# A change to a kernel

A Trainium2 kernel in raw Bass. Each change is traced through the code before it is run; then its result is given, and at the end why.

## The inputs

From the reference program:

~~~python
kernel_name = 'mk_prb_d1_jaxref_r2_8f5741'
~~~

The reference program's inputs, by name, type and shape:

~~~text
L0_attn_x: float32 [2, 4096, 512]
L0_attn_qkv_weight: float32 [1536, 512]
L0_attn_proj_weight: float32 [512, 512]
L0_attn_proj_bias: float32 [512]
L0_ffn_enc_w: float32 [512, 1024]
L0_ffn_enc_b: float32 [1024]
L0_ffn_s2c_w: float32 [1024, 64]
L0_ffn_s2c_b: float32 [64]
L0_ffn_r_w1: float32 [64, 64]
L0_ffn_r_b1: float32 [64]
L0_ffn_r_w2: float32 [64, 8]
L0_ffn_r_b2: float32 [8]
L0_ffn_e_w1: float32 [8, 64, 512]
L0_ffn_e_b1: float32 [8, 512]
L0_ffn_e_w2: float32 [8, 512, 64]
L0_ffn_e_b2: float32 [8, 64]
L0_ffn_c2s_w: float32 [64, 1024]
L0_ffn_c2s_b: float32 [1024]
L0_ffn_dec_w: float32 [1024, 512]
L0_ffn_dec_b: float32 [512]
L0_ffn_ln_g: float32 [512]
L0_ffn_ln_b: float32 [512]
~~~

## The kernel

This version passes the check below. Parts that the changes do not touch are left out, as marked.

~~~python
from contextlib import ExitStack
import concourse.bass as bass
from concourse import mybir
ALU = mybir.AluOpType
ACT = mybir.ActivationFunctionType
AX = mybir.AxisListType
F32 = mybir.dt.float32
F32R = mybir.dt.float32r
I32 = mybir.dt.int32
P = 128
BATCH, SEQ, DIM = 2, 4096, 512
TOK = BATCH * SEQ
BLK = 512
NB = TOK // BLK
NT = BLK // P
TT = TOK // P
KC = DIM // P
HID = 1024
HC = HID // P
MOE = 64
NE = 8
EH = 512
EC = EH // P
NJ = NE * EC
HEADS, HD = 32, 16
HG = P // HD
# ... lines 27 to 35 stand in the diff
SMALL = P + NE + P
KV_ORDER = (14, 15, 8, 9, 10, 11, 12, 13, 0, 1, 2, 3, 4, 5, 6, 7)
def wait(eng, sem, value):
    if value > 0:
        eng.wait_ge(sem, value)
def f32(ap):
    return ap.bitcast(F32)
# ... lines 43 to 48 left out
        return self[name]
class Memory(dict):
    def __init__(self, nc):
        super().__init__()
        self.nc, self.placed, self.floor = nc, [], (nc.sbuf_base + 31) // 32 * 32
    def put(self, stages, name, shape, dt=F32):
# ... lines 55 to 67 stand in the diff
        return at
    def split(self, stages, name, shape):
        self.put(stages, name + "_h", shape, F32R)
        at = self.put(stages, name + "_l", shape, F32R)
        self[name + "_raw"] = self.nc.alloc_sbuf_tensor_at(name + "_raw", list(shape), F32, offset=at)
def pass3(pe, out, w_hi, w_lo, x_hi, x_lo, start, stop):
# ... lines 74 to 76 left out
def place(nc):
    m = Memory(nc)
    put, split = m.put, m.split
# ... lines 80 to 97 left out
    put("CcD", "c2s", [P, HID], F32R)
# ... lines 99 to 109 left out
    split("A", "enc", [P, KC, HID])
# ... lines 111 to 133 left out
        put("A", n, [NJ, P], F32R)
    put("A", "b2t", [P, NE])
    for i in range(2):
        put("A", f"e1_raw{i}", [P, EH])
        put("A", f"e2_raw{i}", [P, EC, MOE])
        put("A", f"es{i}", [P, 2 * EH + 2], F32R)
# ... lines 140 to 146 stand in the diff
        put("BC", n, [P, KC, P])
    for n in ("vth", "vtl"):
        put("BC", n, [P, KC, P], F32R)
    put("BC", "dent", [P, KC, HG])
    put("BC", "denth", [P, KC, HG], F32R)
    put("BC", "zerof", [P, KC * P])
    for n in ("prob", "first", "second", "scr", "pos"):
        put("B", n, [P, TT, NE])
    put("B", "picked", [P, TT, NE], F32R)
    for i in range(2):
        put("B", f"sc{i}", [P, TT + 32, NE])
    for n in ("m1", "m2", "s1", "s2"):
        put("B", n, [P, TT])
    put("AB", "w8", [P, NE])
    put("AB", "trif", [P, P])
    put("B", "tri", [P, P], F32R)
# ... lines 163 to 165 left out
    put("B", "cmp", [P, NE, BLK // 32])
    put("B", "nt", [P, NE])
    put("B", "prod", [P, NE, NE])
    put("B", "base", [P, NE])
    put("B", "late", [P, NS, NE])
    put("B", "lates", [P, NS])
    for i in range(4):
        put("Cc", f"wt{i}", [P, EW], F32R)
    for i in range(3):
        put("Cc", f"gt{i}", [P, NT, P])
        put("Cc", f"yo{i}", [P, NT, MOE])
    put("Cc", "ch", [P, 2, BLK], F32R)
    put("Cc", "cl", [P, 2, BLK], F32R)
# ... lines 179 to 189 stand in the diff
    put("D", "rateh", [P, 3, BLK], F32R)
    put("D", "ratel", [P, 3, BLK], F32R)
    put("D", "out", [P, NT, DIM])
    put("D", "q", [P, KC, BLK])
    put("D", "qh", [P, 2, BLK], F32R)
    put("D", "ql", [P, 2, BLK], F32R)
# ... lines 196 to 199 left out
    for n in ("ga", "gb"):
        put("D", n, [P, 2, NT, MOE])
    put("D", "half", [P, NT, MOE])
    put("D", "mo", [P, NT, 2, MOE])
# ... lines 204 to 207 left out
    at = 0
    for name, n in COLUMNS:
        m[name] = m["cols"][:, at:at + n]
        at += n
    return m
def front(nc, d, T, S):
    with ExitStack() as ctx:
        psum = [ctx.enter_context(nc.psum_tensor("A_" + n, [P, 512], F32)) for n in
# ... lines 216 to 222 left out
        def expert(e):
            es = T[f"es{e % 2}"]
            return (T[f"e1_raw{e % 2}"], T[f"e2_raw{e % 2}"], es,
                    es[:, EH:2 * EH].rearrange("p (j n) -> p j n", n=P))
        block = ctx.enter_context(nc.Block())
        @block.sync
        def _(sp):
# ... lines 230 to 234 left out
            def load_expert(e):
                if e >= 2:
                    sp.wait_ge(S["es_out"], 2 * (e - 2) + 2)
                sp.dma_start(T[f"e1_raw{e % 2}"][:, :], d["e_w1"][:, e * EH:(e + 1) * EH]).then_inc(S[f"e_in{e % 2}"], 16)
                sp.dma_start(T[f"e2_raw{e % 2}"][:, :, :], d["e_w2"][:, e * EC * MOE:(e + 1) * EC * MOE]
                             .rearrange("p (j n) -> p j n", n=MOE)).then_inc(S[f"e_in{e % 2}"], 16)
            def store_expert(e):
                raw1, raw2, es, es2 = expert(e)
                ew = d["ew"][e]
                sp.wait_ge(S["es_out"], 2 * e + 2)
                sp.dma_start(ew[:, E1A:E1A + EH], f32(es[:, 0:EH])).then_inc(S[f"es_stored{e % 2}"], 16)
                sp.dma_start(ew[0:MOE, E1B:E1B + EH], f32(es[0:MOE, 0:EH])).then_inc(S[f"es_stored{e % 2}"], 16)
                sp.dma_start(ew[:, E2:B2 + 2], f32(es[:, EH:2 * EH + 2])).then_inc(S[f"es_stored{e % 2}"], 16)
                sp.dma_start(ew[MOE + 2:P, E1B:E1B + EH], T["zt"][MOE + 2:P, :]).then_inc(S["rows_stored"], 16)
                for r, b1 in enumerate((T["b1h"], T["b1l"])):
                    sp.dma_start(ew[MOE + r, E1B:E1B + EH].rearrange("(j n) -> j n", n=P),
# ... lines 251 to 253 left out
            for c in range(KC):
                sp.dma_start(T["enc_raw"][:, c, :], d["enc_w"][:, c * HID:(c + 1) * HID]).then_inc(S[f"w_in{c}"], 16)
# ... lines 256 to 283 left out
        def _(pool):
# ... lines 285 to 293 left out
            def norm(i):
                pool.wait_ge(S["mv_out"], i * NT + NT)
                wait(pool, S["norm_out"], i * NT)
                pool.tensor_tensor(T["ve"][:, :], T["mv"][:, :, 1], T["eps"][:, :], ALU.add).then_inc(S["ve_out"], 1)
                pool.wait_ge(S["ve_out"], i + 1)
                pool.tensor_tensor(T["rs"][:, :], T["ve"][:, :], T["half_down"][:, :], ALU.pow).then_inc(S["rs_out"], 1)
            norm(0)
            norm(1)
            norm(2)
# ... lines 303 to 316 left out
            for i in range(3, NB):
                norm(i)
        @block.scalar
        def _(act):
            def turn(i, c):
# ... lines 322 to 325 left out
                act.activation(xs[i % 2][:, 0, c, :], bT[c % 2][:, :], ACT.Copy).then_inc(S["xh_out"], 1)
            def weights(n, c):
                act.activation(T[n + "_h"][:, c, :], T[n + "_raw"][:, c, :], ACT.Copy).then_inc(S["wh_out"], 1)
            def encode(i, m):
# ... lines 330 to 336 left out
                act.activation(T["sph"][:, n % 3, :], T["sp_t"][:, m % 2, :], ACT.Copy).then_inc(S["sph_out"], 1)
# ... lines 338 to 345 left out
            def router(i):
                act.wait_ge(S["rt1_done"], i + 1)
                wait(act, S["rhl_out"], i)
                act.activation(T["rh"][:, :], bR[:, :], ACT.Relu, bias=T["r_b1"]).then_inc(S["rh_out"], 1)
                act.wait_ge(S["ctok_out"], i + 1)
                act.activation(T["ctok"][:, i * NT:(i + 1) * NT, MOE:P], T["ctok"][:, i * NT:(i + 1) * NT, 0:MOE],
                               ACT.Copy).then_inc(S["ctok_twice"], 1)
# ... lines 353 to 357 left out
            act.activation(T["s2c"][:, :, 0:MOE], T["s2c_raw"][:, :, 0:MOE], ACT.Copy).then_inc(S["wh_out"], 1)
            act.wait_ge(S["cols_in"], 16)
            act.wait_ge(S["prepared"], 3)
            for i in range(NB):
                for m in range(HC):
# ... lines 363 to 367 left out
                    if i == 0 and m == 3:
                        act.wait_ge(S["b_done"], 2)
                        act.activation(T["b1h"][:, :], bC[0:NJ, 0:P], ACT.Copy).then_inc(S["b1h_out"], 1)
# ... lines 371 to 379 left out
                    if i >= 8 and m == 4:
# ... lines 381 to 384 left out
                        act.activation(es[:, 0:EH], raw1[:, :], ACT.Copy).then_inc(S["esh_out"], 1)
                        act.activation(es2[:, :, 0:MOE], raw2[:, :, :], ACT.Copy).then_inc(S["esh_out"], 1)
# ... lines 387 to 473 left out
        def _(dve):
            def stats(i, t):
                if t == 0:
                    dve.wait_ge(S[f"x_in{i % 2}"], 16 * (i // 2) + 16)
                dve.bn_stats(T["st"][:, t, :], x[i % 2][:, t, :]).then_inc(S["stat_out"], 1)
                if t == NT - 1:
                    dve.wait_ge(S["stat_out"], i * NT + NT)
                    dve.memset(T["held"][:, 0:1], 0.0)
                    for k in range(NT):
                        dve.bn_aggr(T["mv"][:, k, :], T["st"][:, k, :]).then_inc(S["mv_out"], 1)
            def norm(i, t):
                dve.wait_ge(S["rs_out"], i + 1)
                dve.wait_ge(S["mv_out"], i * NT + NT)
                dve.tensor_scalar(x[i % 2][:, t, :], x[i % 2][:, t, :], T["mv"][:, t, 0:1], T["rs"][:, t:t + 1],
                                  ALU.subtract, ALU.mult).then_inc(S["norm_out"], 1)
            def turn(i, c):
                dve.wait_ge(S["xh_out"], i * KC + c + 1)
                dve.tensor_tensor(xs[i % 2][:, 1, c, :], bT[c % 2][:, :], f32(xs[i % 2][:, 0, c, :]), ALU.subtract)\
                    .then_inc(S["xl_out"], 1)
            def weights(n, c, at):
                dve.wait_ge(S["wh_out"], at)
                dve.tensor_tensor(T[n + "_l"][:, c, :], T[n + "_raw"][:, c, :], f32(T[n + "_h"][:, c, :]), ALU.subtract)\
                    .then_inc(S["wl_out"], 1)
            def encode(i, m):
# ... lines 498 to 500 left out
                dve.tensor_tensor(T["spl"][:, n % 3, :], T["sp_t"][:, m % 2, :], f32(T["sph"][:, n % 3, :]), ALU.subtract)\
                    .then_inc(S["spl_out"], 1)
            def content(i):
# ... lines 504 to 507 left out
                dve.tensor_tensor(T["contl"][:, :], T["cont"][:, :], f32(T["conth"][:, :]), ALU.subtract)\
                    .then_inc(S["contl_out"], 1)
            def router(i):
# ... lines 511 to 514 left out
                dve.tensor_tensor(T["rhl"][:, :], T["rh"][:, :], f32(T["rhh"][:, :]), ALU.subtract)\
                    .then_inc(S["rhl_out"], 1)
                dve.wait_ge(S["ctr_done"], i + 1)
                dve.tensor_reduce(T["ctok"][:, i * NT:(i + 1) * NT, 0:MOE],
                                  bC[:, :].rearrange("p (t h c) -> p t c h", t=NT, h=2), AX.X, ALU.add)\
                    .then_inc(S["ctok_out"], 1)
            def logits(i):
                dve.wait_ge(S["logits_done"], i + 1)
                dve.tensor_tensor(T["lg"][:, i * NT:(i + 1) * NT, :],
                                  bL[:, 0:NT * NE].rearrange("p (t e) -> p t e", e=NE),
                                  T["r_b2"].unsqueeze(1).broadcast_to([P, NT, NE]), ALU.add).then_inc(S["lg_out"], 1)
# ... lines 526 to 528 left out
            for t in range(NT):
                stats(0, t)
            for t in range(NT):
                norm(0, t)
# ... lines 533 to 538 left out
            dve.tensor_tensor(T["s2c"][:, :, MOE:P], T["s2c_raw"][:, :, 0:MOE], f32(T["s2c"][:, :, 0:MOE]), ALU.subtract)\
                .then_inc(S["wl_out"], 1)
            for i in range(NB):
                for m in range(HC):
                    encode(i, m)
                    if i == 0 and m == 0:
# ... lines 545 to 549 left out
                        dve.tensor_tensor(T["r1l"][:, :], r_w1, f32(T["r1h"][:, :]), ALU.subtract)\
                            .then_inc(S["prepared"], 1)
                        dve.tensor_tensor(T["r2"][MOE:P, :], r_w2[MOE:P, :], f32(T["r2"][MOE:P, :]), ALU.subtract)\
                            .then_inc(S["prepared"], 1)
                    if i == 0 and m == 1:
                        for t in range(NT):
                            stats(1, t)
                    if i == 0 and m == 2:
                        dve.wait_ge(S["s2c_summed"], 1)
                        dve.scalar_tensor_tensor(out=T["s2c_b"][0:MOE, :], in0=bL[0:MOE, 0:1], scalar=0.5,
                                                 in1=T["s2c_b"][0:MOE, :], op0=ALU.mult, op1=ALU.add)
                        dve.tensor_scalar(T["s2c_b"][MOE:P, :], bL[MOE:P, 0:1], 0.5, None, ALU.mult)\
                            .then_inc(S["prepared"], 1)
                        for t in range(NT):
                            norm(1, t)
                    if i == 0 and m == 3:
                        dve.wait_ge(S["b1h_out"], 1)
                        dve.tensor_tensor(T["b1l"][:, :], bC[0:NJ, 0:P], f32(T["b1h"][:, :]), ALU.subtract)\
# ... lines 568 to 580 left out
                    if i + 2 < NB:
                        if m == 2:
                            stats(i + 2, 0)
                        if m == 3:
                            stats(i + 2, 1)
                        if m == 4:
                            stats(i + 2, 2)
                            stats(i + 2, 3)
                        if m >= 5:
                            for t in ((0,), (1, 2), (3,))[m - 5]:
                                norm(i + 2, t)
# ... lines 592 to 594 left out
                    if i >= 8 and m == 5:
# ... lines 596 to 600 left out
                        dve.tensor_tensor(es[MOE:P, 0:EH], raw1[MOE:P, :], f32(es[MOE:P, 0:EH]), ALU.subtract)\
                            .then_inc(S["es_out"], 1)
                        dve.tensor_copy(f32(es[:, 2 * EH:2 * EH + 2]), T["b2t"][:, e:e + 1].broadcast_to([P, 2]))
                        dve.tensor_tensor(es2[:, :, MOE:P], raw2[:, :, :], f32(es2[:, :, 0:MOE]), ALU.subtract)\
# ... lines 605 to 612 left out
def close_products(dve, T, S, k):
# ... lines 614 to 616 left out
    dve.tensor_tensor(num[:, :, :], total[:, :, 0:P], total[:, :, P:2 * P], ALU.add).then_inc(S["num_out"], 1)
# ... lines 618 to 621 left out
def close_denominators(dve, T, S, s, k):
# ... lines 623 to 630 left out
    for g in range(KC):
        a, z = g * HG, (g + 1) * HG
        dve.tensor_copy(den[:, g, a:z], f32(denth[:, g, :]))
        m = dve.tensor_tensor(den[:, g, 64 + a:64 + z], dent[:, g, :], f32(denth[:, g, :]), ALU.subtract)
    m.then_inc(S["den_out"], 1)
def turn_dve(dve, T, S, k, bank):
    dve.wait_ge(S["vth_out"], k + 1)
    dve.tensor_tensor(T["vtl"][:, :, :], bank[:, :].rearrange("p (g n) -> p g n", g=KC), f32(T["vth"][:, :, :]),
                      ALU.subtract).then_inc(S["vtl_out"], 1)
# ... lines 640 to 643 left out
def project_act(act, T, S, s, k, g, bank):
    act.wait_ge(S["m_done"], k * KC + g + 1)
    act.activation(T[f"mh{s}"][:, g, :], bank[:, :], ACT.Copy).then_inc(S["mh_out"], 1)
def project_dve(dve, T, S, s, k, g, bank):
    dve.wait_ge(S["mh_out"], k * KC + g + 1)
    dve.tensor_tensor(T[f"ml{s}"][:, g, :], bank[:, :], f32(T[f"mh{s}"][:, g, :]), ALU.subtract)\
# ... lines 650 to 655 left out
def turn_act(act, T, S, k, bank):
    act.wait_ge(S["vt_done"], k + 1)
    act.activation(T["vth"][:, :, :], bank[:, :].rearrange("p (g n) -> p g n", g=KC), ACT.Copy)\
        .then_inc(S["vth_out"], 1)
def dispatch_dve(dve, T, S):
# ... lines 661 to 672 left out
    dve.tensor_tensor(prob[:, :, :], lg[:, :, :], over(s1), ALU.subtract).then_inc(S["lgm_out"], 1)
    yield
    dve.wait_ge(S["exp_out"], 1)
    then(dve.tensor_reduce(s1[:, :], scr[:, :, :], AX.X, ALU.add))
# ... lines 677 to 681 left out
    earlier = T["w8"][:, :].unsqueeze(1).broadcast_to(wide)
# ... lines 683 to 690 left out
    then(dve.scalar_tensor_tensor(out=prob[:, :, :], in0=first[:, :, :], scalar=-2.0, in1=prob[:, :, :],
                                  op0=ALU.mult, op1=ALU.add))
# ... lines 693 to 695 left out
    dve.tensor_tensor(T["picked"][:, :, :], first[:, :, :], second[:, :, :], ALU.add).then_inc(S["picked_out"], 1)
    then(dve.tensor_tensor(s1[:, :], m1[:, :], m2[:, :], ALU.add))
# ... lines 698 to 704 left out
    for shift in (1, 2, 4, 8, 16, 32):
        then(dve.tensor_tensor(b[:, 32:32 + TT, :], a[:, 32:32 + TT, :], a[:, 32 - shift:32 + TT - shift, :], ALU.add))
# ... lines 707 to 711 left out
    then(dve.tensor_reduce(T["nt"][:, :], T["cmp"][:, :, :], AX.X, ALU.add))
    then(dve.tensor_tensor(T["prod"][:, :, :], T["nt"][:, :].unsqueeze(1).broadcast_to([P, NE, NE]), T["tri8"][:, :, :],
                           ALU.mult))
    then(dve.tensor_reduce(T["base"][:, :], T["prod"][:, :, :], AX.X, ALU.add))
    then(dve.tensor_tensor(T["late"][:, :, :], T["g512"][:, :].unsqueeze(2).broadcast_to([P, NS, NE]),
                           T["base"][:, :].unsqueeze(1).broadcast_to([P, NS, NE]), ALU.is_ge))
    then(dve.tensor_reduce(T["lates"][:, :], T["late"][:, :, :], AX.X, ALU.add))
    dve.tensor_scalar(T["eidx"][:, :], T["lates"][:, :], -1.0, None, ALU.add).then_inc(S["eidx_out"], 1)
    yield
    dve.wait_ge(S["count_out"], 1)
    then(dve.tensor_tensor(pos[:, :, :], pos[:, :, :], a[:, 31:31 + TT, :], ALU.add))
    then(dve.tensor_tensor(pos[:, :, :], pos[:, :, :], T["base"][:, :].unsqueeze(1).broadcast_to(wide), ALU.add))
    yield
    for out, hot in ((T["idx1"], first), (T["idx2"], second)):
        then(dve.tensor_tensor(scr[:, :, :], hot[:, :, :], pos[:, :, :], ALU.mult))
        then(dve.tensor_reduce(s1[:, :], scr[:, :, :], AX.X, ALU.add))
        dve.tensor_copy(out[:, :], s1[:, :]).then_inc(S["idx_out"], 1)
        yield
def keyvalue(nc, d, T, S):
    with ExitStack() as ctx:
        psum = [ctx.enter_context(nc.psum_tensor("B_" + n, [P, 512], F32)) for n in
                ("A0", "A1", "A2", "A3", "KV0", "KV1", "KV2", "X")]
        bA, bK, bX = psum[0:4], psum[4:7], psum[7]
        xs = [T["xs0"], T["xs1"]]
        kh, kl, v, total = T["kh"], T["kl"], T["v"], T["total"]
        HALF = TT // 2
# ... lines 738 to 746 left out
        def _(pool):
# ... lines 748 to 757 left out
            def scatter(k):
                t, second = divmod(k, 2)
                pool.indirect_dma_start(
                    d["slots"][:, :],
                    bass.IndirectOffsetOnAxis(ap=T["idx2" if second else "idx1"][:, t:t + 1], axis=0),
# ... lines 763 to 778 left out
        def _(act):
            def tile(n):
                act.wait_ge(S["k_done"], n + 1)
                wait(act, S["outer_done"], n - 1)
                act.activation(kh[:, n % 2, :], bK[2 * n % 3][:, :], ACT.Relu).then_inc(S["kh_out"], 1)
                if n == HALF:
                    totals(0)
                act.wait_ge(S["v_done"], n + 1)
                act.activation(v[:, n % 2, :, 0:P], bK[(2 * n + 1) % 3][:, :].rearrange("p (g f) -> p g f", g=KC),
                               ACT.Relu).then_inc(S["vh_out"], 1)
            def totals(k):
                act.wait_ge(S["outer_done"], HALF * (k + 1))
                wait(act, S["den_out"], k)
                for g in range(KC):
                    act.activation(total[:, g, :], bA[g][:, 0:VW], ACT.Copy).then_inc(S["total_out"], 1)
            for n in range(TT):
# ... lines 795 to 798 left out
                if n == X_RANK:
                    act.wait_ge(S["count_done"], 1)
                    act.activation(T["pos"][:, :, :], bX[:, :].rearrange("p (t e) -> p t e", e=NE), ACT.Copy)\
                        .then_inc(S["count_out"], 1)
                if n == X_CNT:
                    act.wait_ge(S["count_done"], 2)
                    act.wait_ge(S["b_consts"], 3)
                    act.activation(T["sc0"][:, 32:32 + TT, :], bX[:, :].rearrange("p (t e) -> p t e", e=NE), ACT.Copy)\
                        .then_inc(S["count_out"], 1)
                if 20 <= n < 20 + KC:
                    c = n - 20
                    act.wait_ge(S["w_in0"], 32)
                    act.activation(T["wp_h"][:, c, :], T["wp_raw"][:, c, :], ACT.Copy).then_inc(S["wh_out"], 1)
                if n == X_TURN:
                    turn_act(act, T, S, 0, bX)
                if X_M <= n < X_M + KC:
                    project_act(act, T, S, 1, 0, n - X_M, bX)
            totals(1)
        @block.tensor
        def _(pe):
# ... lines 819 to 834 left out
            def outer(n):
                if n == 0:
                    pe.wait_ge(S["prepared"], 13)
                pe.wait_ge(S["kl_out"], n + 1)
                pe.wait_ge(S["vl_out"], n + 1)
                if n == HALF:
# ... lines 841 to 848 stand in the diff
                project(n, "k")
                if n:
                    outer(n - 1)
                if n == X_RANK:
                    pe.wait_ge(S["picked_out"], 1)
                    pe.wait_ge(S["tri_out"], 4)
                    pe.matmul(bX[:, :], T["tri"][:, :], T["picked"][:, :, :].rearrange("p t e -> p (t e)"), start=True,
                              stop=True).then_inc(S["count_done"], 1)
                if n == X_CNT:
                    pe.wait_ge(S["count_out"], 1)
                    pe.matmul(bX[:, :], T["ones"][:, 0:1].broadcast_to([P, P]),
                              T["picked"][:, :, :].rearrange("p t e -> p (t e)"), start=True, stop=True)\
                        .then_inc(S["count_done"], 1)
                if n == X_TURN:
                    pe.wait_ge(S["count_out"], 2)
                    turn_pe(pe, T, S, 0, bX)
                if X_M <= n < X_M + KC:
                    wait(pe, S["ml_out"], n - X_M)
                    project_pe(pe, T, S, 0, n - X_M, bX)
# ... lines 868 to 870 left out
        def _(dve):
            def key(n):
                dve.wait_ge(S["kh_out"], n + 1)
                dve.scalar_tensor_tensor(out=kl[:, n % 2, :], in0=bK[2 * n % 3][:, :], scalar=0.0,
                                         in1=f32(kh[:, n % 2, :]), op0=ALU.max, op1=ALU.subtract)\
                    .then_inc(S["kl_out"], 1)
            def value(n):
                dve.wait_ge(S["vh_out"], n + 1)
                dve.scalar_tensor_tensor(out=v[:, n % 2, :, P:2 * P],
                                         in0=bK[(2 * n + 1) % 3][:, :].rearrange("p (g f) -> p g f", g=KC), scalar=0.0,
                                         in1=f32(v[:, n % 2, :, 0:P]), op0=ALU.max, op1=ALU.subtract)\
# ... lines 882 to 884 left out
            for i in range(2):
                k = dve.tensor_copy(v[:, i, :, 2 * P:VW], T["dent"][:, :, 0:2])
# ... lines 887 to 889 left out
            for n in range(TT):
# ... lines 891 to 900 left out
                if n == X_TURN:
                    turn_dve(dve, T, S, 0, bX)
                if 20 <= n < 20 + KC:
                    c = n - 20
                    dve.wait_ge(S["wh_out"], W_WP + c + 1)
                    dve.tensor_tensor(T["wp_l"][:, c, :], T["wp_raw"][:, c, :], f32(T["wp_h"][:, c, :]), ALU.subtract)\
                        .then_inc(S["wl_out"], 1)
                if X_M <= n < X_M + KC:
                    project_dve(dve, T, S, 1, 0, n - X_M, bX)
LAG = 3
W_C2S = W_DEC + HC + KC
def experts(nc, d, T, S):
    with ExitStack() as ctx:
        psum = [ctx.enter_context(nc.psum_tensor("C_" + n, [P, 512], F32)) for n in
                ("H0", "H1", "H2", "H3", "O0", "O1", "T", "Y")]
        bH, bO, bT, bY = psum[0:4], psum[4:6], psum[6], psum[7]
        wt = [T[f"wt{i}"] for i in range(4)]
        gt, yo = ([T[f"{n}{i}"] for i in range(3)] for n in ("gt", "yo"))
        ch, cl, hidh, hidl, eo = T["ch"], T["cl"], T["hidh"], T["hidl"], T["eo"]
# ... lines 920 to 923 left out
        def _(sp):
# ... lines 925 to 927 left out
                sp.dma_start(gt[g % 3][:, :, :], d["slots"][g * BLK:(g + 1) * BLK, :]
                             .rearrange("(p j) c -> p j c", j=NT)).then_inc(S[f"gt_in{g % 3}"], 16)
            def load_expert(g):
                if g >= 4:
                    sp.wait_ge(S["e2_done"], (g - 4) * EC + EC)
# ... lines 933 to 939 stand in the diff
                    .then_inc(S[f"wt_in{g % 4}"], 16)
            def store(g):
                sp.wait_ge(S["yo_out"], g + 1)
                sp.dma_start(d["eo"][g * BLK:(g + 1) * BLK, :].rearrange("(p j) c -> p j c", j=NT), yo[g % 3][:, :, :])\
                    .then_inc(S[f"eo_stored{g % 3}"], 16)
            load_slots(0)
            for g in range(NS):
                load_expert(g)
# ... lines 948 to 954 stand in the diff
                        .then_inc(S["w_in2"], 16)
                    sp.dma_start(T["bias2"][:, :, :], d["bias2"][:, :, :]).then_inc(S["vec_in"], 16)
                    sp.dma_start(T["ln_g"][:, :], d["ln_g"][:, :]).then_inc(S["vec_in"], 16)
# ... lines 958 to 963 stand in the diff
            for g in range(NS - 6, NS):
                store(g)
            for k in range(3):
                sp.wait_ge(S[f"eo_stored{k}"], 16 * NS // 3)
# ... lines 968 to 974 stand in the diff
            pool.memset(pbf[:, :], 0.0).then_inc(S["c_consts"], 1)
            pool.wait_ge(S["c_consts"], 4)
            pool.memset(fanf[0:MOE, :, :], 1.0).then_inc(S["c_consts"], 1)
            for k, row in enumerate((64, 96)):
                pool.wait_ge(S["c_consts"], 5 + k)
                pool.memset(pbf[row:row + 1, :], 1.0).then_inc(S["c_consts"], 1)
            n = 7
            for half in range(2):
                v = fanf[32 * half:32 * half + 32, :, :]
                for cm, st, base in ((-HD, 1, 0), (HD, -1, HD - 1)):
                    pool.wait_ge(S["c_consts"], n)
                    pool.affine_select(out=v, in_=v, compare_op=ALU.is_ge, fill=0.0, base=base,
                                       pattern=[[st * P, KC], [st, P]], channel_multiplier=cm)\
                        .then_inc(S["c_consts"], 1)
                    n += 1
            pool.wait_ge(S["c_consts"], 11)
            pool.wait_ge(S["vec_in"], 32)
            pool.tensor_tensor(T["bias"][:, :], T["bias2"][:, 0, :], T["bias2"][:, 1, :], ALU.add)
        @block.scalar
        def _(act):
# ... lines 995 to 997 left out
            def content(g):
# ... lines 999 to 1001 left out
                act.activation(ch[:, g % 2, :], bT[:, :], ACT.Copy).then_inc(S["ch_out"], 1)
            def close(g):
                act.wait_ge(S["e2_done"], g * EC + EC)
                wait(act, S["tout_done"], g - 1)
                act.activation(eo[:, g % 2, :], bO[g % 2][:, :], ACT.Identity, bias=f32(wt[g % 4][:, B2:B2 + 1]))\
                    .then_inc(S["eo_out"], 1)
            content(0)
            for n in range(LAST + LAG):
# ... lines 1010 to 1014 left out
                if n < LAST:
                    act.wait_ge(S["e1_done"], n + 1)
                    wait(act, S["e2_done"], n - 3)
                    act.activation(hidh[:, n % 4, :], bH[n % 4][:, :], ACT.Relu).then_inc(S["hidh_out"], 1)
                if j == 3 and 2 <= g < 2 + len(DEC):
                    name, c = DEC[g - 2]
                    act.wait_ge(S["w_in1" if name == "dec" else "w_in2"], 32)
                    act.activation(T[name + "_h"][:, c, :], T[name + "_raw"][:, c, :], ACT.Copy).then_inc(S["wh_out"], 1)
                if j == 3 and g == 16:
                    act.wait_ge(S["w_in3"], 32)
                    act.activation(T["c2s"][:, :], T["c2s_raw"][:, :], ACT.Copy).then_inc(S["wh_out"], 1)
        @block.tensor
        def _(pe):
# ... lines 1028 to 1037 left out
            def turn_out(g):
# ... lines 1039 to 1042 left out
                for t in range(NT):
                    k = pe.transpose(bY[:, t * P:(t + 1) * P], eo[:, g % 2, t * P:(t + 1) * P], T["ident"][:, :])
                k.then_inc(S["tout_done"], 1)
            def first(n):
                g, j = divmod(n, EC)
                w = wt[g % 4]
# ... lines 1049 to 1055 left out
                if n == 0:
                    pe.wait_ge(S["cl_ones"], 2)
                o = slice(E1A + j * P, E1A + (j + 1) * P)
                b = slice(E1B + j * P, E1B + (j + 1) * P)
                pe.matmul(bH[n % 4][:, :], w[:, o], ch[:, g % 2, :], start=True, stop=False)
                pe.matmul(bH[n % 4][:, :], w[:, b], cl[:, g % 2, :], start=False, stop=True).then_inc(S["e1_done"], 1)
            def second(n):
                g, j = divmod(n, EC)
                o = slice(E2 + j * P, E2 + (j + 1) * P)
# ... lines 1065 to 1067 left out
                pe.matmul(bO[g % 2][:, :], wt[g % 4][:, o], hidh[:, n % 4, :], start=(j == 0), stop=False)
                pe.matmul(bO[g % 2][:, :], wt[g % 4][:, o], hidl[:, n % 4, :], start=False, stop=(j == EC - 1))\
# ... lines 1070 to 1081 left out
            for g in range((LAST + LAG - 2) // EC - 1, NS):
                turn_out(g)
        @block.vector
        def _(dve):
            close_products(dve, T, S, 1)
# ... lines 1087 to 1093 stand in the diff
                    dve.wait_ge(S["e1_done"], (g - 2) * EC + EC)
                dve.tensor_tensor(cl[0:MOE, g % 2, :], bT[0:MOE, :], f32(ch[0:MOE, g % 2, :]), ALU.subtract)\
                    .then_inc(S["cl_out"], 1)
            def close_tile(g):
                dve.wait_ge(S["tout_done"], g + 1)
                wait(dve, S[f"eo_stored{g % 3}"], 16 * (g // 3))
                dve.tensor_reduce(yo[g % 3][:, :, :], bY[:, :].rearrange("p (t h c) -> p t c h", t=NT, h=2), AX.X, ALU.add)\
# ... lines 1101 to 1104 left out
            for n in range(LAST + LAG):
# ... lines 1106 to 1108 left out
                if n < LAST:
                    dve.wait_ge(S["hidh_out"], n + 1)
                    wait(dve, S["e2_done"], n - 3)
                    dve.scalar_tensor_tensor(out=hidl[:, n % 4, :], in0=bH[n % 4][:, :], scalar=0.0,
                                             in1=f32(hidh[:, n % 4, :]), op0=ALU.max, op1=ALU.subtract)\
# ... lines 1114 to 1118 left out
                if j == 3 and g == 1:
                    dve.wait_ge(S["c_consts"], 11)
# ... lines 1121 to 1124 left out
                if j == 3 and 2 <= g < 2 + len(DEC):
                    name, c = DEC[g - 2]
                    dve.wait_ge(S["wh_out"], W_DEC + g - 1)
                    dve.tensor_tensor(T[name + "_l"][:, c, :], T[name + "_raw"][:, c, :], f32(T[name + "_h"][:, c, :]),
                                      ALU.subtract).then_inc(S["wl_out"], 1)
                if j == 3 and g == 16:
                    dve.wait_ge(S["wh_out"], W_C2S + 1)
                    dve.tensor_tensor(T["c2s"][MOE:P, :], T["c2s_raw"][MOE:P, :], f32(T["c2s"][MOE:P, :]), ALU.subtract)\
# ... lines 1133 to 1135 left out
def decode(nc, d, T, S, out_dram):
    with ExitStack() as ctx:
        psum = [ctx.enter_context(nc.psum_tensor("D_" + n, [P, 512], F32)) for n in
                ("D0", "D1", "D2", "D3", "X0", "X1", "Y0", "Y1")]
        bD, bX, bY, bR = psum[0:4], psum[4:6], psum[6], psum[7]
        xs, rate, rateh, ratel, out = (T[n] for n in ("xsd", "rate", "rateh", "ratel", "out"))
        q, qh, ql, qnh, qnl = (T[n] for n in ("q", "qh", "ql", "qnh", "qnl"))
# ... lines 1143 to 1171 left out
        def _(pool):
            def scale(i):
                pool.wait_ge(S["norm_out"], NB * NT + i * NT)
                pool.tensor_tensor(T["ve"][:, :], T["mv"][:, :, 1], T["eps4"][:, :], ALU.add).then_inc(S["ve_out"], 1)
                pool.wait_ge(S["ve_out"], NB + i + 1)
                pool.tensor_tensor(T["rs"][:, :], T["ve"][:, :], T["half_down"][:, :], ALU.pow).then_inc(S["rs_out"], 1)
            def gather(i, k):
# ... lines 1179 to 1182 left out
                pool.indirect_dma_start((gb if second else ga)[:, i % 2, t, :], None, d["eo"][:, :],
                                        bass.IndirectOffsetOnAxis(ap=T["idx2" if second else "idx1"][:, n:n + 1], axis=0))\
# ... lines 1185 to 1187 left out
            for i in range(NB):
# ... lines 1189 to 1193 left out
                for t in range(NT):
                    pool.tensor_tensor(x[i % 2][:, t, :], x[i % 2][:, t, :], T["bias"][:, :], ALU.add)\
# ... lines 1196 to 1199 left out
                        for k in ks:
                            gather(i + 1, k)
            pool.wait_ge(S["mv_out"], 2 * NB * NT)
            scale(NB - 1)
        @block.scalar
        def _(act):
# ... lines 1206 to 1216 stand in the diff
                act.activation(midh[:, :], bY[:, :], ACT.Copy).then_inc(S["midh_out"], 1)
            def rates(i, k):
                n = i * HC + k
                act.wait_ge(S["c2s_done"], n + 1)
                wait(act, S["ratel_out"], n - 1)
                act.activation(rate[:, k % 2, :], bY[:, :], ACT.Tanh, bias=T["c2s_b"][:, k:k + 1], scale=0.5)\
                    .then_inc(S["rate_out"], 1)
                act.wait_ge(S["rate_out"], n + 1)
                before, last = divmod(n - 3, HC)
                if last == HC - 1:
                    wait(act, S["dec_done"], before * NT + NT)
                else:
                    wait(act, S["deck_done"], before * (HC - 1) + last + 1)
                act.activation(rateh[:, n % 3, :], rate[:, k % 2, :], ACT.Copy).then_inc(S["rateh_out"], 1)
            def share(i, m):
                n = i * KC + m
                act.wait_ge(S["qn_out"], n + 1)
                wait(act, S["y_done"], i * NT)
                act.activation(qnh[:, m, :], q[:, m, :], ACT.Copy).then_inc(S["qnh_out"], 1)
# ... lines 1236 to 1243 stand in the diff
                    middle(0)
                    rates(0, 0)
                    rates(0, 1)
                act.wait_ge(S["den_done"], i * KC + KC)
                wait(act, S["dsum_out"], i)
                act.activation(dlow[:, :], bR[64:64 + HEADS, :], ACT.Copy).then_inc(S["dlow_out"], 1)
                for k in range(HC):
                    if k + 2 < HC:
                        rates(i, k + 2)
                    if k == 1:
# ... lines 1254 to 1257 left out
                        act.activation(rc2[0:HEADS, :], rc[:, :], ACT.Copy).then_inc(S["rch_out"], 1)
# ... lines 1259 to 1265 left out
        @block.tensor
        def _(pe):
            def query(i, m):
                n = i * KC + m
                if m == 0:
# ... lines 1271 to 1276 stand in the diff
                for c in range(KC):
                    k = pass3(pe, bX[m % 2][:, :], T["wq_h"][:, c, s], T["wq_l"][:, c, s], xs[:, 0, c, :], xs[:, 1, c, :],
                              c == 0, c == KC - 1)
                k.then_inc(S["q_done"], 1)
            def middle(i):
                pe.wait_ge(S["mo_out"], i * NT + NT)
                wait(pe, S["rate_out"], i * HC)
                for t in range(NT):
                    k = pe.transpose(bY[:, t * P:(t + 1) * P], mo[:, t, :, :].rearrange("p h c -> p (h c)"),
                                     T["ident"][:, :])
                k.then_inc(S["mid_done"], 1)
            def rates(i, k):
                pe.wait_ge(S["midl_out"], i + 1)
                if k:
                    pe.wait_ge(S["rate_out"], i * HC + k)
                s = slice(k * P, (k + 1) * P)
                pe.matmul(bY[:, :], T["c2s"][:, s], midh[:, :], start=True, stop=False)
                pe.matmul(bY[:, :], T["c2s"][:, s], midl[:, :], start=False, stop=True).then_inc(S["c2s_done"], 1)
            def denominators(i, m):
                den = T[f"den{i * BLK // SEQ}"]
                pe.wait_ge(S["ql_out"], i * KC + m + 1)
                if m == 0:
                    wait(pe, S["qn_out"], i * KC)
                pe.matmul(bR[:, :], den[:, m, :], qh[:, m % 2, :], start=(m == 0), stop=False)
                pe.matmul(bR[:, :], den[:, m, :], ql[:, m % 2, :], start=False, stop=(m == KC - 1))\
                    .then_inc(S["den_done"], 1)
            def fan(i, m):
                pe.wait_ge(S["rcl_out"], i + 1)
                wait(pe, S["qn_out"], i * KC + m)
                pe.matmul(bR[:, :], T["fan"][:, m, :], rc2[:, :], start=True, stop=True).then_inc(S["fan_done"], 1)
            def attend(i, t):
                mh, ml = (T[f"{n}{i * BLK // SEQ}"] for n in ("mh", "ml"))
                if t >= 2 or i == NB - 1:
# ... lines 1310 to 1315 stand in the diff
                    pe.matmul(bX[t % 2][:, :], qnh[:, g, o], mh[:, g, :], start=(g == 0), stop=False)
                    pe.matmul(bX[t % 2][:, :], qnh[:, g, o], ml[:, g, :], start=False, stop=False)
                    k = pe.matmul(bX[t % 2][:, :], qnl[:, g, o], mh[:, g, :], start=False, stop=(g == KC - 1))
                k.then_inc(S["y_done"], 1)
            def decoder_sum():
# ... lines 1321 to 1342 left out
            for i in range(NB + 1):
                ahead, behind = i < NB, i > 0
                if ahead:
                    for m in range(KC):
                        query(i, m)
                        if m == 0 and i:
                            middle(i)
                        if 1 <= m <= 2 and i:
                            rates(i, m - 1)
                        if m:
                            denominators(i, m - 1)
                    if i == 0:
                        decoder_sum()
                        middle(0)
                        rates(0, 0)
                        rates(0, 1)
# ... lines 1359 to 1365 left out
                if ahead:
                    for t in range(NT):
                        decoder_bias(i, t)
                    for k in range(HC):
                        decoder(i, k)
                        if k + 2 < HC:
                            rates(i, k + 2)
# ... lines 1373 to 1375 left out
        def _(dve):
            def mixture(i):
# ... lines 1378 to 1383 left out
                for t in range(NT):
                    n = i * NT + t
                    wide = [P, 2, MOE]
                    dve.wait_ge(S["half_out"], n + 1)
                    dve.scalar_tensor_tensor(out=mo[:, t, :, :], in0=gb[:, i % 2, t, :].unsqueeze(1).broadcast_to(wide),
                                             scalar=T["w2"][:, n:n + 1],
                                             in1=half[:, t, :].unsqueeze(1).broadcast_to(wide),
                                             op0=ALU.mult, op1=ALU.add).then_inc(S["mo_out"], 1)
            def query(i, m):
# ... lines 1393 to 1399 stand in the diff
                dve.tensor_tensor(midl[:, :], bY[:, :], f32(midh[:, :]), ALU.subtract).then_inc(S["midl_out"], 1)
            def rates(i, k):
                n = i * HC + k
                dve.wait_ge(S["rateh_out"], n + 1)
                dve.tensor_tensor(ratel[:, n % 3, :], rate[:, k % 2, :], f32(rateh[:, n % 3, :]), ALU.subtract)\
                    .then_inc(S["ratel_out"], 1)
            def stats(i, t):
                dve.wait_ge(S["dec_out"], i * NT + t + 1)
                dve.bn_stats(T["st"][:, t, :], out[:, t, :]).then_inc(S["stat_out"], 1)
                if t == NT - 1:
                    dve.wait_ge(S["stat_out"], (NB + i) * NT + NT)
                    dve.memset(T["held"][:, 1:2], 0.0)
                    for k in range(NT):
                        dve.bn_aggr(T["mv"][:, k, :], T["st"][:, k, :]).then_inc(S["mv_out"], 1)
            def norm(i, t):
                n = i * NT + t
                dve.wait_ge(S["mv_out"], (NB + i) * NT + NT)
                dve.scalar_tensor_tensor(out=out[:, t, :], in0=out[:, t, :], scalar=T["mv"][:, t, 0:1], in1=T["ln_g"][:, :],
                                         op0=ALU.subtract, op1=ALU.mult).then_inc(S["norm_out"], 1)
            def add(i, t):
                n = i * NT + t
                dve.wait_ge(S["norm_out"], NB * NT + n + 1)
                dve.wait_ge(S["rs_out"], NB + i + 1)
                dve.wait_ge(S["xb_out"], n + 1)
                dve.scalar_tensor_tensor(out=out[:, t, :], in0=out[:, t, :], scalar=T["rs"][:, t:t + 1],
                                         in1=x[i % 2][:, t, :], op0=ALU.mult, op1=ALU.add).then_inc(S["added"], 1)
            def attend(i, t):
# ... lines 1427 to 1429 left out
                dve.tensor_tensor(out[:, t, :], bX[t % 2][:, :], out[:, t, :], ALU.add).then_inc(S["y_out"], 1)
# ... lines 1431 to 1434 left out
            def share_low(i, m):
                n = i * KC + m
                dve.wait_ge(S["qnh_out"], n + 1)
                dve.tensor_tensor(qnl[:, m, :], q[:, m, :], f32(qnh[:, m, :]), ALU.subtract).then_inc(S["qnl_out"], 1)
            def decoder_sum():
                dve.wait_ge(S["dec_summed"], 1)
                dve.wait_ge(S["vec_in"], 48)
                dve.scalar_tensor_tensor(out=out[:, 0, :], in0=out[:, 1, :], scalar=2.0, in1=bD[0][:, :],
                                         op0=ALU.mult, op1=ALU.add).then_inc(S["dec_biased"], 1)
# ... lines 1444 to 1446 left out
                dve.tensor_tensor(rows[96:P, :], out[96:P, 0, :], f32(rows[96:P, :]), ALU.subtract)\
# ... lines 1448 to 1450 left out
            decoder_sum()
            mixture(0)
            middle(0)
            rates(0, 0)
            rates(0, 1)
# ... lines 1456 to 1475 stand in the diff
                    query(i, 2)
                    rates(i, 1)
                if behind:
                    add(i - 1, 2)
                    add(i - 1, 3)
# ... lines 1481 to 1484 left out
                if ahead:
                    dve.wait_ge(S["dlow_out"], i + 1)
                    wait(dve, S["rc_out"], i)
                    dve.scalar_tensor_tensor(out=dsum[:, :], in0=bR[0:HEADS, :], scalar=DEN_EPS, in1=dlow[:, :],
                                             op0=ALU.add, op1=ALU.add).then_inc(S["dsum_out"], 1)
# ... lines 1490 to 1498 left out
                if ahead:
                    for k in range(HC):
                        if k + 2 < HC:
                            rates(i, k + 2)
                        if k == 1:
                            dve.wait_ge(S["rch_out"], i + 1)
                            dve.tensor_tensor(rc2[HEADS:2 * HEADS, :], rc[:, :], f32(rc2[0:HEADS, :]), ALU.subtract)\
# ... lines 1506 to 1511 left out
def build(nc, d, out_dram):
    d = dict(d)
    d["xs"] = nc.dram_tensor("xs_scratch", [NB, P, 2, KC, BLK], F32).ap()
    d["ew"] = nc.dram_tensor("ew_scratch", [NE, P, EW], F32).ap()
    d["slots"] = nc.dram_tensor("slots_scratch", [NS * BLK, P], F32).ap()
    d["eo"] = nc.dram_tensor("eo_scratch", [NS * BLK, MOE], F32).ap()
    with ExitStack() as ctx:
        S = Sems(nc, ctx)
        T = place(nc)
# ... lines 1521 to 1524 left out
def kernel(**inputs):
# ... lines 1526 to 1532 left out
    def every(v):
        return np.broadcast_to(v.reshape(1, -1), (P, v.size))
# ... lines 1535 to 1537 left out
    vectors = {
# ... lines 1539 to 1541 left out
        "r_b1": twice(a["r_b1"].reshape(MOE, 1)),
        "s2c_b": twice(a["s2c_b"].reshape(MOE, 1)),
        "r_b2": every(a["r_b2"]),
    }
    host = {
        "x": a["x"].reshape(TOK // P, P, DIM),
        "enc_w": chunked(a["enc_w"]),
        "s2c_w": np.concatenate([chunked(a["s2c_w"]).reshape(P, HC, MOE)] * 2, axis=2).reshape(P, HC * P),
        "e_w1": twice(a["e_w1"].transpose(1, 0, 2).reshape(MOE, NE * EH)),
        "e_w2": chunked(a["e_w2"].reshape(NE * EH, MOE)),
        "c2s_w": twice(a["c2s_w"]),
# ... lines 1553 to 1572 left out
~~~

## The check

Each version is built for the chip and then run in the instruction-level simulator with its race detector on. The run must end, and the outputs must be finite and agree with the reference within bounds. A version can fail by a data race, a semaphore race, a deadlock, NaN or inf, wrong values, a read of memory that it has not written, or a refusal by the build. The simulator fills memory that was never written with NaN and refuses most reads of bytes that still belong to an earlier tile. The race detector takes semaphore waits and drains, with what follows from them, as order. Queue order serves between TensorE's matmuls and transposes, except in the row-tile case below; on another engine it does not order a compute instruction's write after an earlier compute instruction's read, whatever the distance. It also counts as data races, when nothing orders them, two engines on one PSUM bank and 32-partition quadrant, reads included; two matmuls from different row tiles of one tiling mode into one bank and quadrant; and two Pool instructions in which different Q7 cores both read or both write the same 16 partitions, the cores being counted from each operand's start partition. A wait on an engine's compute instruction covers its earlier compute instructions. Most reads of SBUF or PSUM bytes last written under another tensor's name are refused, padding included.

## Change 1, to the kernel above

~~~diff
--- before.py
+++ after.py
@@ -27,9 +27,10 @@
 LN_EPS = 1e-5
 DEN_EPS = 1e-15
 VW = 2 * P + 2
+VROW = 3 * P
 NS = 2 * TOK // BLK + NE - 1
-E1A, E2, B2, E1B = 0, EH, 2 * EH, 2 * EH + 2
-EW = 3 * EH + 2
+E1A, E2, B2, E1B = 0, EH, 2 * EH, 2 * EH + P
+EW = 3 * EH + P
 BIAS_ROWS = 80
 COLUMNS = (("enc_b", HC), ("c2s_b", HC), ("e_b1", NJ), ("r_b1", 1), ("s2c_b", 1), ("r_b2", NE))
 COLS = sum(n for _, n in COLUMNS)
@@ -55,13 +56,14 @@
         size = 4
         for n in shape[1:]:
             size *= n
+        step = 512 if size >= 512 else 32
         size = (size + 31) // 32 * 32
         taken = sorted((a, b) for a, b, s in self.placed if set(s) & set(stages))
-        at = self.floor
+        at = (self.floor + step - 1) // step * step
         for a, b in taken:
             if at + size <= a:
                 break
-            at = max(at, b)
+            at = max(at, (b + step - 1) // step * step)
         assert at + size <= self.nc.sbuf_usable_end, (name, at + size)
         self.placed.append((at, at + size, stages))
         self[name] = self.nc.alloc_sbuf_tensor_at(name, list(shape), dt, offset=at)
@@ -140,7 +142,7 @@
     split("BC", "wp", [P, KC, DIM])
     for n in ("kh", "kl"):
         put("B", n, [P, 2, DIM], F32R)
-    put("B", "v", [P, 2, KC, VW], F32R)
+    put("B", "v", [P, 2, KC, VROW], F32R)
     put("BC", "total", [P, KC, VW])
     put("BC", "mask", [P, HG, HD])
     for n in ("num", "numm"):
@@ -179,11 +181,10 @@
     put("Cc", "hidh", [P, 4, BLK], F32R)
     put("Cc", "hidl", [P, 4, BLK], F32R)
     put("Cc", "eo", [P, 2, BLK])
-    put("Cc", "c2s_raw", [P, HID])
+    put("c", "c2s_raw", [P, HID])
     put("Cc", "fanf", [P, KC, P])
     put("Cc", "blank", [P, BLK])
     put("Cc", "pbf", [P, P])
-    put("Cc", "onesf", [MOE, BLK])
     put("Cc", "bias2", [P, 2, DIM])
     put("cD", "xsd", [P, 2, KC, BLK], F32R)
     put("D", "rate", [P, 2, BLK])
@@ -841,8 +842,8 @@
                     pe.wait_ge(S["total_out"], KC)
                 for g in range(KC):
                     s = slice(g * P, (g + 1) * P)
-                    pe.matmul(bA[g][:, 0:VW], kh[:, n % 2, s], v[:, n % 2, g, :], start=(n % HALF == 0), stop=False)
-                    m = pe.matmul(bA[g][:, 0:VW], kl[:, n % 2, s], v[:, n % 2, g, :], start=False,
+                    pe.matmul(bA[g][:, 0:VW], kh[:, n % 2, s], v[:, n % 2, g, 0:VW], start=(n % HALF == 0), stop=False)
+                    m = pe.matmul(bA[g][:, 0:VW], kl[:, n % 2, s], v[:, n % 2, g, 0:VW], start=False,
                                   stop=(n % HALF == HALF - 1))
                 m.then_inc(S["outer_done"], 1)
             for n in range(TT):
@@ -933,7 +934,7 @@
                     sp.wait_ge(S["eo_out"], g - 3)
                 e = sp.value_load(T["eidx"][0:1, g:g + 1], min_val=0, max_val=NE - 1)
                 rows = P if g < 4 else BIAS_ROWS
-                sp.dma_start(f32(wt[g % 4][:, 0:E1B]), d["ew"][bass.ds(e, 1), :, 0:E1B].rearrange("e p w -> (e p) w"))\
+                sp.dma_start(f32(wt[g % 4][:, 0:B2 + 2]), d["ew"][bass.ds(e, 1), :, 0:B2 + 2].rearrange("e p w -> (e p) w"))\
                     .then_inc(S[f"wt_in{g % 4}"], 16)
                 sp.dma_start(f32(wt[g % 4][0:rows, E1B:EW]),
                              d["ew"][bass.ds(e, 1), 0:rows, E1B:EW].rearrange("e p w -> (e p) w"))\
@@ -948,7 +949,6 @@
                 if g + 1 < NS:
                     load_slots(g + 1)
                 if g == 2:
-                    sp.dma_start(T["c2s_raw"][:, :], d["c2s_w"][:, :]).then_inc(S["w_in3"], 16)
                     sp.dma_start(T["dec_raw"][:, :, :], d["dec_w"][:, :].rearrange("p (c n) -> p c n", n=DIM))\
                         .then_inc(S["w_in1"], 16)
                     sp.dma_start(T["wq_raw"][:, :, :], d["wqp"][0].rearrange("p (c n) -> p c n", c=KC))\
@@ -958,6 +958,7 @@
                 if g == 8:
                     sp.wait_ge(S["den_out"], BATCH)
                     sp.wait_ge(S["m_done"], BATCH * KC)
+                    sp.dma_start(T["c2s_raw"][:, :], d["c2s_w"][:, :]).then_inc(S["w_in3"], 16)
                     sp.dma_start(f32(T["xsd"][:, :, :, :]), d["xs"][0]).then_inc(S["xsd_in"], 16)
                 if g >= 6:
                     store(g - 6)
@@ -968,7 +969,7 @@
         @block.gpsimd
         def _(pool):
             fanf, pbf = T["fanf"], T["pbf"]
-            pool.memset(T["onesf"][:, :], 1.0).then_inc(S["c_consts"], 1)
+            pool.memset(T["eo"][0:MOE, 0, :], 1.0).then_inc(S["c_consts"], 1)
             pool.wait_ge(S["c_consts"], 1)
             pool.memset(T["blank"][:, :], 0.0).then_inc(S["c_consts"], 1)
             pool.memset(fanf[:, :, :], 0.0).then_inc(S["c_consts"], 1)
@@ -1087,7 +1088,7 @@
             turn_dve(dve, T, S, 1, bY)
             dve.wait_ge(S["c_consts"], 1)
             for i in range(2):
-                dve.tensor_copy(cl[MOE:P, i, :], T["onesf"][:, :]).then_inc(S["cl_ones"], 1)
+                dve.tensor_copy(cl[MOE:P, i, :], T["eo"][0:MOE, 0, :]).then_inc(S["cl_ones"], 1)
             def content(g):
                 dve.wait_ge(S["ch_out"], g + 1)
                 if g >= 2:
@@ -1206,11 +1207,12 @@
             def query(i, m):
                 n = i * KC + m
                 act.wait_ge(S["q_done"], n + 1)
+                wait(act, S["den_done"], n - 1)
+                act.activation(qh[:, m % 2, :], bX[m % 2][:, :], ACT.Relu).then_inc(S["qh_out"], 1)
+                if m == 0 and i:
+                    middle(i)
                 wait(act, S["qnl_out"], n - KC + 1)
                 act.activation(q[:, m, :], bX[m % 2][:, :], ACT.Relu).then_inc(S["q_out"], 1)
-                act.wait_ge(S["q_out"], n + 1)
-                wait(act, S["den_done"], n - 1)
-                act.activation(qh[:, m % 2, :], q[:, m, :], ACT.Copy).then_inc(S["qh_out"], 1)
             def middle(i):
                 act.wait_ge(S["mid_done"], i + 1)
                 wait(act, S["c2s_done"], i * HC)
@@ -1236,8 +1238,6 @@
             for i in range(NB):
                 for m in range(KC):
                     query(i, m)
-                    if m == 0 and i:
-                        middle(i)
                     if 1 <= m <= 2 and i:
                         rates(i, m - 1)
                 if i == 0:
@@ -1271,6 +1271,7 @@
                     pe.wait_ge(S["xsd_in"], 16 * i + 16)
                 if m >= 2:
                     pe.wait_ge(S["q_out"], n - 1)
+                    pe.wait_ge(S["ql_out"], n - 1)
                 else:
                     wait(pe, S["y_out"], (i - 2) * NT + 3 + m)
                 s = slice(m * P, (m + 1) * P)
@@ -1310,6 +1311,7 @@
                     pe.wait_ge(S["y_out"], i * NT + t - 1)
                 else:
                     pe.wait_ge(S["q_out"], (i + 1) * KC + t + 3)
+                    pe.wait_ge(S["ql_out"], (i + 1) * KC + t + 3)
                 o = slice(t * P, (t + 1) * P)
                 for g in range(KC):
                     pe.wait_ge(S["qnl_out"], i * KC + g + 1)
@@ -1393,7 +1395,9 @@
                 n = i * KC + m
                 dve.wait_ge(S["qh_out"], n + 1)
                 wait(dve, S["den_done"], n - 1)
-                dve.tensor_tensor(ql[:, m % 2, :], q[:, m, :], f32(qh[:, m % 2, :]), ALU.subtract).then_inc(S["ql_out"], 1)
+                dve.scalar_tensor_tensor(out=ql[:, m % 2, :], in0=bX[m % 2][:, :], scalar=0.0,
+                                         in1=f32(qh[:, m % 2, :]), op0=ALU.max, op1=ALU.subtract)\
+                    .then_inc(S["ql_out"], 1)
             def middle(i):
                 dve.wait_ge(S["midh_out"], i + 1)
                 wait(dve, S["c2s_done"], i * HC)
@@ -1456,20 +1460,21 @@
             for i in range(NB + 1):
                 ahead, behind = i < NB, i > 0
                 if behind:
-                    for t in range(NT):
+                    for t in range(NT - 1):
                         stats(i - 1, t)
-                    norm(i - 1, 0)
                 if ahead and behind:
                     query(i, 0)
                     middle(i)
                 if behind:
-                    add(i - 1, 0)
+                    stats(i - 1, NT - 1)
+                    norm(i - 1, 0)
                     norm(i - 1, 1)
-                    add(i - 1, 1)
                 if ahead and behind:
                     query(i, 1)
                     rates(i, 0)
                 if behind:
+                    add(i - 1, 0)
+                    add(i - 1, 1)
                     norm(i - 1, 2)
                     norm(i - 1, 3)
                 if ahead and behind:
~~~

### Trace

1. The diff, hunk by hunk.
- Constants: VROW = 384. E1B goes 1026 to 1152 and EW 1538 to 1664.
- `Memory.put`: tiles of 512 bytes or more start on 512-byte steps.
- `v` rows grow from 258 to 384 words. `c2s_raw` moves from stages "Cc" to "c". `onesf` is removed.
- `outer`: both matmuls read `v[..., 0:VW]`.
- Expert load: first piece ends at B2 + 2 instead of E1B.
- The `c2s_raw` DMA moves from g == 2 to g == 8, after `den_out` and `m_done`.
- Pool's ones and DVE's `cl` copy use `eo[0:MOE, 0, :]`.
- ACT `query`: `qh` now comes from bX, `middle(i)` moves inside, then `q` comes from bX.
- PE `query` and `attend` gain `ql_out` waits.
- DVE `query`: `ql` is computed from bX and `qh`.
- DVE loop: stats, norm and add are reordered around the queries.

2. Expert record. E1A covers 0..511, E2 512..1023, B2 1024..1025, E1B 1152..1663, and EW is 1664. Does anyone read the hole 1026..1151? The store writes `E2:B2 + 2`, exactly 514 columns from `es[:, EH:2 * EH + 2]`. The load takes 0:1026 and 1152:1664. `first` at j = 3 reads 384:512 and 1536:1664; `second` at j = 3 reads 896:1024; the bias reads 1024:1025. The hole is untouched.

3. `v`. Columns 0:128 and 128:256 are written by `value`, and 256:258 by `v[:, i, :, 2 * P:VW]`. The matmuls stop at 258, so the new padding 258..383 is never read. The output stays 258 fp32, 1032 bytes, inside one bank.

4. Allocation. In the loop, `at` starts rounded up and each move takes `(b + step - 1) // step * step`; the fit test uses the rounded `at`, so tiles of shared stages do not overlap. `v` grows by 2·4·126·4 = 4032 bytes in stage B. Each wt goes from 6176 after rounding to 6656, 480 more, 1920 for four; removing `onesf` gives 2048 back. Many put lines are left out, so the total against `sbuf_usable_end` cannot be formed; a small risk remains.

5. `c2s_raw` in "c" may now lie over "BC" tiles. Is every reader of those done before the DMA? SP waits `den_out` ≥ 2 and `m_done` ≥ 8 before issuing it. The last `m_done` follows PE's reads of `wp`, `vth` and `vtl`, and `vtl_out` covers DVE's earlier product work. `den_out` covers the denominators. The same two waits guard `xsd`, which has the same freedom of placement. The ACT reader waits `w_in3` ≥ 32 at g == 16, after both 16-increments, one earlier from encoder chunk 3 and this one. DVE follows through `wh_out`. SP's `den_out` and `m_done` waits at g == 8 are on closing work only, and no cycle appears.

6. Ones in `eo`. Pool writes eo[0:64, 0, :] and increments `c_consts` to 1. DVE waits for 1 and copies into cl[64:128] twice, `cl_ones` = 2. Can ACT `close(0)` overwrite eo slot 0 before those reads? `close(0)` waits `e2_done` ≥ 4; PE's `first(0)` waits `cl_ones` ≥ 2, and those e2 matmuls come after it on PE. Pool's write, DVE's reads and ACT's write are chained. The source is F32 and starts at partition 0, legal for DVE.

7. Decode `query`, i = 0, m = 0, n = 0. ACT waits `q_done` ≥ 1, writes `qh[:, 0, :]` by Relu from bX[0], and increments `qh_out` to 1. It skips `middle`, `wait(act, S["qnl_out"], -3)` emits nothing, and then it issues `act.activation(q[:, m, :], bX[m % 2][:, :], ACT.Relu)`, a second read of bX[0]. DVE waits `qh_out` ≥ 1, `wait(dve, S["den_done"], -1)` emits nothing, and `scalar_tensor_tensor` reads `in0=bX[m % 2][:, :]`, also bX[0], all 128 partitions.

8. Does anything order the ACT read for `q` against the DVE read for `ql`? DVE's whole `query` body is printed and waits on neither `q_out` nor anything ACT increments after `q`. ACT has no wait on `ql_out` between its two activations. The `qh_out` increment comes before ACT's second read. So both engines may read bX[0], quadrants 0 to 3, at once. The Trainium skill's page on PSUM says ScalarE and VectorE on one bank and quadrant collide even when both only read, and the check counts reads too.

9. A middle trip, i = 5, m = 1, n = 21. ACT writes qh, `qh_out` = 22, then waits `qnl_out` ≥ 18, which share_low of block 4 supplies, and reads bX[1] again. DVE waits `qh_out` ≥ 22 and `den_done` ≥ 20, then reads bX[1]. Neither wait refers to the other read. For m = 0 and i > 0, ACT's `middle(i)` stands between its two reads and waits `mid_done` and `c2s_done`. PE's `middle(i)` waits `mo_out` and `rate_out`, not `ql_out`, so it gives no order with this `ql`. The last trip, n = 63, has the same pair on bX[1].

10. The new PE waits. `query` at m ≥ 2 waits `q_out` ≥ n - 1 and `ql_out` ≥ n - 1, which keeps PE from rewriting a bank before either reader of it is done. `attend` at t < 2 waits for both as well. These order PE against the readers, leaving the two readers unordered between themselves. The values are right as well: relu(bX) and max(bX, 0) - qh keep the old split.

11. DVE reorder. `query(i, 0)` now stands before `stats(i - 1, 3)`; PE's query(i, 0) waits only `y_out` of block i - 2. `middle(i)` on DVE needs `midh_out`, reached by ACT after `qh_out`. PE `middle(i)` comes after query(i, 0) and before query(i, 1). PE query(i, 2) needs `q_out` and `ql_out` ≥ 4i + 1, both supplied without it. `norm(i - 1, 0)` follows all four stats, whose `mv_out` it waits for. No cycle is found in printed lines.

12. Weighing. Layout, `eo` and `c2s_raw` close; the space total stays open but is only a possibility. The ACT and DVE reads of bX are unordered from the first decode query on, with the increment placed before ACT's second read. The forecast is a PSUM bank conflict reported as a data race, ahead of any other failure.

Verdict before the run: it fails with a data race (chance of passing: 4 in 100).

### Result

The version failed with a data race.

~~~text
PsumBankConflict: PSUM bank conflict (core 0): DVE READ(D_X0) and the earlier Activation READ(D_X0) both use PSUM bank 4, partitions 0-31, and nothing orders them: the earlier instruction is Activation instruction #800 and engine DVE is only synchronized with Activation instructions through #799.
Prior Instruction I-14164 : ACT Activation out=[dt.float32@q_188_set:[[2048, 128], [1, 512]]] in=[dt.float32@D_X0_set:[[512, 128], [1, 512]], 0, 1, 0] func=ActivationFunctionType.Relu  update:S[q_out]++1
Current Instruction I-20553 : DVE TensorScalarPtr wait:S[qh_out]>=1 out=[dt.float32r@ql_190_set:[[1024, 128], [1, 512]]] in=[dt.float32@D_X0_set:[[512, 128], [1, 512]], 0, dt.float32@qh_189_set:[[1024, 128], [1, 512]]] op0=AluOpType.max reverse0=False op1=AluOpType.subtract reverse1=False apply_transpose=False is_tensor_scalar_addr=False is_scalar_tensor_tensor=True is_tensor_tensor_scan=False negate_second_output=False  update:S[ql_out]++1
~~~

## Trying a fix

Steps 7 and 8 already found this. Activation #800, I-14164, is the `q` Relu read of D_X0 (`bX[0]`), the prior instruction. DVE I-20553, the `ql` operation, waits only `qh_out` >= 1, hence synchronization through #799, the `qh` read. The added `q_out` >= n + 1 wait on DVE supplies the missing order.

~~~diff
--- before.py
+++ after.py
@@ -1395,4 +1395,5 @@
                 n = i * KC + m
                 dve.wait_ge(S["qh_out"], n + 1)
+                dve.wait_ge(S["q_out"], n + 1)
                 wait(dve, S["den_done"], n - 1)
                 dve.scalar_tensor_tensor(out=ql[:, m % 2, :], in0=bX[m % 2][:, :], scalar=0.0,
~~~

Each DVE read of `bX[m % 2]` now follows both ACT reads, on all 64 trips. At m = 0 it also waits for ACT `middle(i)`, whose PE transpose needs `mo_out` but not this `ql`, and `qnl_out` comes from the previous block, so no cycle is seen. SBUF use is unchanged, and the build already passed. A fault later in decode, hidden so far by this one, is the remaining risk, and a modest one. Chance of passing: 87 in 100.

The patched version passed the check.

The run confirms the patch under the check; it was not run on a chip. The patch cures the fault: the DVE read now follows both ACT reads. It gives up the overlap of `ql` with ACT's `q` read and, at m = 0 in later blocks, with ACT's `middle(i)`. The try's sentence on m = 0 holds only for i > 0: ACT `query` calls `middle(i)` under `if m == 0 and i:`, and `middle(0)` comes after block 0's queries. As `ql_out` now implies `q_out`, PE's paired `q_out` waits add nothing. The absence of a cycle rested partly on left-out lines.

## Why change 1 failed

The deciding rule is in the check's text, and the Trainium skill's PSUM page agrees: ScalarE and VectorE reads on one bank and quadrant collide, with error 1004 and mostly wrong data when they overlap. Before change 1, ACT read bX once, into `q`, and waited for `q_out` before making `qh`; DVE computed `ql` from `q` in SBUF, so DVE `query` did not read bX. A chip run that overlaps the two reads would be harmed; this version's overlap on a chip is not run.

The trace in hindsight. The forecast before the run was right, and step 8 decided it by the true cause; step 7 found the pair at n = 0, the one the message names.

Step 10 is false in "`attend` at t < 2 waits for both as well": at i == NB - 1 the code takes the `y_out` branch and waits for neither. Step 11 is false in "waits only `y_out` of block i - 2": at m == 0 `query` also waits `xsd_in` ≥ 16 * i + 16. Step 3 is false in "Columns 0:128 and 128:256 are written by `value`": DVE's `value` writes only `v[:, n % 2, :, P:2 * P]`, and columns 0:128 are written by ACT's `tile`. Step 5 is false in "which has the same freedom of placement": `xsd` is put in "cD", so unlike `c2s_raw` in "c" it may not share bytes with "D" tiles; over "BC" tiles the two are equally free. None of these touches the cause.

Step 4's open space total is settled for this version: it built and ran. Step 5 leaned partly on left-out lines for the "BC" readers. The patched version's pass shows no checker fault in the layout, `eo`, `c2s_raw` or the DVE reorder.

To carry over. When a change makes two engines read one PSUM bank in the same 32-partition quadrant, look at which instruction carries the increment the other engine waits for. A second read issued after that increment needs its own order, reads against reads included.
